# A change to a kernel

A Trainium2 kernel in raw Bass. Each change is traced through the code before it is run; then its result is given, and at the end why.

## The inputs

From the reference program:

~~~python
kernel_name = 'mk_flamingo_gated_d1_seqx_r2_437b8b'
~~~

The reference program's inputs, by name, type and shape:

~~~text
x: float32 [8, 1024, 512]
ctx_768: float32 [8, 1024, 384]
g_xattn: float32 [1]
g_ffn: float32 [1]
L0_xattn_Wq: float32 [512, 512]
L0_xattn_Wk: float32 [384, 512]
L0_xattn_Wv: float32 [384, 512]
L0_xattn_Wo: float32 [512, 512]
L0_xattn_bo: float32 [512]
L0_ffn_Wq: float32 [512, 512]
L0_ffn_bq: float32 [512]
L0_ffn_Wk: float32 [512, 512]
L0_ffn_bk: float32 [512]
L0_ffn_Wv: float32 [512, 512]
L0_ffn_bv: float32 [512]
L0_ffn_Wp: float32 [512, 512]
L0_ffn_bp: float32 [512]
L0_ffn_Wr: float32 [15, 512]
L0_ffn_br: float32 [15]
L0_ffn_Ws: float32 [2, 512]
L0_ffn_bs: float32 [2]
L0_ffn_temperature: float32 [16, 1, 1]
L0_ffn_query_embedding: float32 [16, 1, 32]
~~~

## The kernel

This version passes the check below. Parts that the changes do not touch are left out, as marked.

~~~python
from contextlib import ExitStack
import concourse.bass as bass
from concourse import mybir
F32 = mybir.dt.float32
F32R = mybir.dt.float32r
ACT = mybir.ActivationFunctionType
ALU = mybir.AluOpType
AX = mybir.AxisListType
B, N, DM, DC = 8, 1024, 512, 384
P = 128
TT = N // P
HALF = N // 2
NG = DM // P
STEPS = 2 * TT
EPS = 1e-5
NE = 15
GC = 18
SH = 16
TOPK = 3
AHEAD = 3
BANKS = 8
HALVES = 2 * NG
TURN = NG * STEPS
class Phase:
    def __init__(self, ffn):
        self.ffn = ffn
        self.D = 32 if ffn else 64
        self.G = P // self.D
        self.KC = (DM if ffn else DC) // P
        self.W = 4 if ffn else 0
        self.SCALE = float(self.D) ** -0.5
        self.SLOTS = 2 if ffn else 4
        self.MROW = 96 if ffn else 64
        self.NP = 10 if ffn else 7
        self.APART = 1 if ffn else 0
        self.UNITS = 2 * TT if ffn else TT
        self.SUM = 32 if ffn else 64
        self.AT = AT[ffn]
        self.first = B if ffn else 0
    def copies(self):
        if self.ffn:
            return [("q", "hi", 0, 0), ("k", "hi", 0, 1), ("q", "lo", 32, 0), ("k", "hi", 32, 1), ("q", "hi", 64, 0), ("k", "lo", 64, 1)]
        return [("q", "hi", 0, 0), ("k", "hi", 0, 2), ("q", "lo", 64, 0), ("k", "hi", 64, 2), ("q", "hi", 0, 1), ("k", "lo", 0, 3)]
    def score_passes(self):
        return [(1, 0)] if self.ffn else [(2, 0), (3, 1)]
    def m_stack(self):
        return 0 if self.ffn else 1
    def one_stack(self):
        return 1 if self.ffn else 3
    def chunks(self, kind):
        return self.KC if kind in ("pk", "vp") else NG
    def is_added(self, T):
        return 0 < T % TT < TT - self.APART
    def scores(self, T, e):
        return (TURN * B * PHASES[0].G if self.ffn else 0) + (T - TURN * self.first) * self.G + e + 1
    def adds(self, T, e):
        before = PHASES[0].adds(TURN * B - 1 - PHASES[0].APART, PHASES[0].G - 1) if self.ffn else 0
        t = T - TURN * self.first
        return before + (t // TT * (TT - 1 - self.APART) + t % TT - 1) * self.G + e + 1
    def ring(self, T, e):
        t = T - TURN * self.first
        return (t - t // TT - 1) * self.G + e
    def ring_prior(self, T, e):
        m = self.ring(T, e) - self.NP
        if T % TT == 0 or m < 0:
            return None
        s, head = divmod(m, self.G)
        return s + s // (TT - 1) + 1 + TURN * self.first, head
    def copied(self, g, e):
        return g // 2 + 1 if e < PHASES[0].G else (g - NG * B) // 2 + 1
AT = (dict(p=[2.5, 15.14, 35.81, 48.12], over=7.63, held=0, mx0=-7.37, mxn=12.3, ctx=[18.4, 40.15, 13.68], load=[19.73, 48.58], norm=[28.97, 50.99], turned=[27.96, 23.9], vp=[38.13, 3], out=[1.5, 1.69], xr=-21.46, split=38.75, off={"ad": -0.59, "ln": 0.31, "pka": -0.33, "pkl": -1.14, "s2": 5.61, "gt": -1.09, "sma": -2.26, "trl": 2.36, "l2": 0.99, "mx": 0.07, "tra": 0.09, "mxr": -0.9}),
      dict(p=[0.69, 18.6, 36, 50], over=6.09, held=0, mx0=-5.5, mxn=12.04, load=[51.51, 62.62], norm=[43.61, 30.7], turned=[30.5, 37.03], vp=[39, 3], out=[-1.13, 3.73], xr=-13.34, off={"trl": -0.94, "ad": -2.39, "tra": 1.65, "l2": 2.38, "cp": -4.87, "hsl": 0.44, "ev": -0.54, "ln": -0.9, "hs": -1.11, "sma": -1.35, "pqa": 1.36, "pkl": 0.75, "s3": 0.52, "pka": -0.28, "ssa": -0.53}))
PHASES = Phase(False), Phase(True)
def stage(j):
    return PHASES[j >= B]
BATCH_HAS = {kind: n for n, kinds in (
    (1, ("cl", "xl", "cx", "cxl", "ln", "la", "lb", "l2", "tr", "tra", "trl", "wv", "wo", "xr")), (2, ("gs", "ge", "gm")),
    (NG, ("wl", "pq", "pk", "pqa", "pka", "pql", "pkl", "ss", "ssa", "s2", "s3", "s3p", "sd", "mx", "mxr", "mc", "mt", "ml", "md", "vl")),
    (TT, ("vp", "vpe", "vs", "ol", "op", "ope", "xb", "st", "xq")), (HALVES, ("sm", "sma", "ev", "acc", "gt", "ga", "hs", "hsl", "hw")),
    (TURN, ("S", "ex", "ad", "PV"))) for kind in kinds}
def batch(it):
    return it[1] // BATCH_HAS[it[0]] if it[0] in BATCH_HAS else 0
class Plan:
    def __init__(self):
        self.work, self.step = {}, {}
        self.weights()
        for j in range(2 * B):
            self.load(j)
            for i in range(NG):
                self.project(NG * j + i)
                self.maxima(NG * j + i)
            self.values(j)
            self.attend(j)
            self.finish(j)
        self.change()
        self.items, self.banks = self.run()
    def add(self, item, engine, step, after=()):
        assert item not in self.work, item
        self.work[item] = (engine, after)
        self.step[item] = step + stage(batch(item)).AT["off"].get(item[0], 0)
# ... lines 101 to 118 left out
    def change(self):
        whole = PHASES[0].KC - 1
        used = [("vp", TT * B - 1, whole), ("pk", NG * B - 1, 1, whole)]
        at = TURN * (B - 1)
        self.add(("fi", 0), "sp", at + 28, used)
        self.add(("fb", 0), "dve", at + 28, [("fi", 0), ("cd", 0)])
        for i in range(2):
            last = STEPS * (NG * B - 1 + i) - 1
            self.add(("cz", i), "sp", last + 1, [("S", last, PHASES[0].G - 1)])
            self.add(("co", i), "sp", last + 1, [("cz", i)])
    def attend(self, j):
        ph, G = stage(j), stage(j).G
        for T in range(TURN * j, TURN * (j + 1)):
# ... lines 132 to 153 left out
            if jt == TT - 1:
                b = T + 1
                self.add(("sm", h), "pe", b, [("ad", T - ph.APART, G - 1), ("ex", T, G - 1), ("sm", h - 1)])
                self.add(("sma", h), "act", b + 0.3, [("sm", h), ("ev", h - 1)])
                self.add(("ev", h), "dve", b + 0.6, [("sma", h), ("PV", T), ("ev", h - 1), ("hw", h - 1)])
                if ph.ffn:
                    self.add(("gt", h), "pe", b + 1, [("ev", h), ("fb", 0)])
                    if h // 2 % NG < NG - 1:
                        self.add(("ga", h), "dve", b + 1.2, [("gt", h)])
                    else:
                        part = 2 * (h // HALVES) + h % 2
                        self.add(("gs", part), "dve", b + 1.2, [("gt", h)])
                        self.add(("ge", part), "act", b + 1.3, [("gs", part)])
                        self.add(("gm", part), "dve", b + 1.4, [("ge", part), ("ope", TT * j - 1)])
                self.add(("hs", h), "act", b + 1, [("ev", h)])
                self.add(("hsl", h), "dve", b + 1.2, [("hs", h), ("gt", h)])
                self.add(("hw", h), "sp", b + 1.5, [("hsl", h)])
    def project(self, g):
        ph, j = stage(g // NG), g // NG
        last_g, last_head = stage((g - 1) // NG), stage((g - 1) // NG).G - 1
        copied = [("sd", g - 1, last_head), ("mx", g - 1, last_g.UNITS - 1)]
        source = lambda kind, n: ("cxl", j, 2) if kind == "pk" and not ph.ffn else ("trl", j, n, NG - 1)
        at, over = ph.AT["p"][(g + 2) % NG] + (g - 2) // NG * TURN, ph.AT["over"]
        self.add(("wl", g), "sp", at - 3, [("pk", g - 1, 1, last_g.chunks("pk") - 1), ("pq", g - 1, 1, NG - 1)] + [("ws", i) for i in range(2)] + [("fs", 4 * NG - 1)] * ph.ffn)
        for i, (n, kind) in enumerate(((0, "pq"), (0, "pk"), (1, "pq"), (1, "pk"))):
            b, whole = at + i * over / 4, ph.chunks(kind)
            for c in range(whole):
                after = [(kind, g, n, c - 1)] if c else [("wl", g), ("sd", g - 1, last_head), source(kind, n)]
                self.add((kind, g, n, c), "pe", b + c * over / 4 / whole, after)
            b += over / 4
            done = [(kind, g, n, whole - 1), (kind + "a", g, n - 1), (kind + "a", g - 1, 1)]
            if kind == "pk" or not ph.ffn:
                self.add((kind + "a", g, n), "act", b, done + copied)
                self.add((kind + "l", g, n), "dve", b, [(kind + "a", g, n), (kind + "l", g, n - 1)])
                continue
            earlier = ("s2", g, 0) if n else ("s2", g - 1, 1)
            before = [("s3p", g - 1, n), ("pqa", g - 1, 1), earlier]
            before += [("vp", TT * B - 1, PHASES[0].KC - 1), ("pk", NG * B - 1, 1, PHASES[0].KC - 1)] if g == NG * B else []
            self.add(("pqa", g, n), "act", b, done + before)
            self.add(("ss", g, n), "pe", b + 0.1, [("pqa", g, n), ("fb", 0)])
            self.add(("ssa", g, n), "act", b + 0.2, [("ss", g, n), earlier])
            self.add(("s2", g, n), "dve", b + 0.3, [("ssa", g, n)])
            self.add(("s3", g, n), "act", b + 0.4, [("s2", g, n), ("s3", g, n - 1)] + copied)
            self.add(("s3p", g, n), "pool", b + 0.5, [("s3", g, n), ("s3p", g, n - 1)])
        last = "s3p" if ph.ffn else "pql"
        before = (g - 1) * STEPS - 1
        after = [(kind, g, n) for n in range(2) for kind in (last, "pkl")] + [("S", before, stage((g - 2) // NG).G - 1)]
        for e in range(ph.G):
            self.add(("sd", g, e), "sp", max(at + over, before) + 0.1 * e, after + [("sd", g - 1, last_head), ("sd", g, e - 1)] + [("co", g - NG * B)])
# ... lines 203 to 244 left out
        whole = ph.chunks("vp")
        freed = [("ws", w) for w in range(4)] if j == 0 else []
        before = ("op", TT * (j - 1) - 1, NG - 1) if j > 1 else ("vp", TT - 1, whole - 1)
# ... lines 248 to 259 left out
        whole = stage(j + 1).chunks("vp")
# ... lines 261 to 274 left out
    TILED = {"PV": "columns", "sm": "columns", "mx": "rows"}
    TAKES = {"pe": {"S": (0.456, 0.66), "S/f": (0.228, 0.43), "PV": (1, 1.25), "mx": (0.662, 0.77), "mx/f": (0.435, 0.545), "sm": (1.009, 1.13),
                    "sm/f": (1.854, 1.97), "tr": (0.41, 0.62), "mt": (0.08, 0.31), "ss": (0.87, 1.06), "gt": (0.81, 1.05),
                    "pq": (0.684, 0.885), "pk": (0.684, 0.885), "vp": (0.684, 0.885), "op": (0.684, 0.885)},
             "act": {"cx": (0.96, 1.06), "ex": (0.485, 0.6), "fh": (0.52, 0.63), "hs": (0.53, 0.63), "l2": (2.83, 2.92), "la": (0.6, 0.68),
                     "pka": (0.485, 0.6), "pka/f": (0.575, 0.68), "pqa": (0.485, 0.6), "pqa/f": (1.15, 1.27), "s3": (1.38, 1.48), "sma": (1.17, 1.26),
                     "ssa": (1.84, 1.93), "tra": (0.49, 0.6), "vpe": (0.5, 0.6), "wh": (2.3, 2.3), "ge": (0.17, 0.26), "ce": (0.5, 0.5)},
             "dve": {"ev": (2.06, 2.15), "ga": (0.15, 0.23), "hsl": (0.6, 0.69), "lb": (1.96, 2.04), "ln": (3, 3.08), "mc": (0.15, 0.25), "ml": (0.2, 0.28),
                     "mxr": (1.135, 1.22), "ope": (0.66, 0.75), "pkl": (0.6, 0.69), "pkl/f": (0.66, 0.75), "pql": (0.6, 0.69), "s2": (2.07, 2.15),
                     "trl": (0.6, 0.69), "vpe": (0.6, 0.69), "wlo": (2.25, 2.3), "fl": (0.6, 0.69), "ca": (1, 1), "cd": (1, 1), "fb": (1.2, 1.2), "gs": (0.9, 1.0), "gm": (2.6, 2.7)},
             "pool": {"ad": (1.24, 1.29), "cxl": (2.33, 2.37), "s3p": (1.24, 1.29), "xb": (1.24, 1.29)},
             "sp": {"cl": (1, 5.7), "xl": (1, 9.7), "wr": (1, 8.6), "ws": (2, 7.2), "fr": (1, 3), "fs": (2, 3), "ci": (8, 8), "fi": (3, 4), "cz": (1, 5.5),
                    "co": (4, 1.7), "wl": (4, 3.8), "wv": (2, 7.2), "wo": (2, 7.2), "vs": (1, 2.5), "vl": (1, 6.1), "hw": (2, 3), "ol": (1, 4.2),
                    "sd": (6, 6.6), "sd/f": (6, 3.5), "md": (1, 1.7), "xr": (4, 3.3), "st": (1, 3.5), "xq": (1, 3.3)}}
    ISSUE, SIGNAL, REFILL, ENTER, LEAVE = 0.62, 0.09, 0.107, 0.09, 0.11
    SHARED = ("hsl", "fl")
    def takes(self, it):
        engine = self.work[it][0]
        table, kind = self.TAKES[engine], it[0]
        busy, seen = table.get(kind + "/f" * stage(batch(it)).ffn) or table[kind]
        return (busy * self.ISSUE, busy * self.ISSUE + seen) if engine == "sp" else (busy, seen + self.SIGNAL * (engine != "pe"))
# ... lines 296 to 298 left out
        for it, (_, after) in work.items():
# ... lines 300 to 308 left out
        busy, freed, banks = [None] * BANKS, [float(i) for i in range(BANKS)], {}
        events, order, now, tiled = [], [], 0.0, None
        self.at = {}
        def some(kind, n):
            if n > 1:
                pairs = sorted((b for b in range(0, BANKS, 2) if not busy[b] and not busy[b + 1]), key=lambda b: max(freed[b:b + 2]))[:n // 2]
                return [x for b in pairs for x in (b, b + 1)] if len(pairs) == n // 2 else None
            empty = [b for b in range(BANKS) if not busy[b]]
            return [min(empty, key=lambda b: (not busy[b ^ 1], freed[b]))] if empty else None
# ... lines 318 to 371 left out
        self.end = now
        return order, banks
class Order:
    TAKER = {"tr": "trl", "pk": "pkl", "pq": "pql", "ss": "s2", "mt": "ml", "sm": "ev", "vp": "vpe", "op": "ope", "gt": "ga", "mx": "mxr", "S": "ex", "PV": "ev"}
    def __init__(self, items, banks):
        self.items = items
        self.bank = {unit: b if unit[0] == "mx" else b[0] for unit, b in banks.items()}
        pos = {it: i for i, it in enumerate(items)}
        self.before, first, ends, last = {}, {}, {}, [None] * BANKS
        for it in items:
            if it[0] not in self.TAKER:
                continue
            unit = self.unit(it)
            ends[unit] = it
            if unit in first:
                continue
            first[unit] = it
            self.before[unit] = list(dict.fromkeys(last[x] for x in banks[unit] if last[x]))
            for taker, mine in self.takers(unit, banks[unit]):
                for x in mine:
                    last[x] = taker
        self.first = first
        self.ends = {it for unit, it in ends.items() if unit[0] not in ("S", "acc")}
        self.full = {self.unit(it): n + 1 for n, it in enumerate(x for x in items if x in self.ends)}
        takers = {taker for unit in first for taker, _ in self.takers(unit, banks[unit])}
        counts, self.drained = {"act": 0, "dve": 0}, {}
        for it in items:
            if it in takers:
                if it[0] == "ex":
                    self.drained[it] = ("ex", stage(batch(it)).scores(*it[1:]))
                else:
                    engine = "act" if it[0] == "pqa" or (it[0] == "vpe" and not stage(batch(it)).ffn) else "dve"
                    counts[engine] += 1
                    self.drained[it] = (engine, counts[engine])
        for unit, prior in self.before.items():
            assert all(pos[x] < pos[first[unit]] for x in prior)
    @staticmethod
    def unit(it):
        if it[0] == "PV":
            return ("acc", it[1] // TT)
        return it[:2] if it[0] in ("vp", "op") else it[:3] if it[0] in ("pq", "pk") else it
    @staticmethod
    def takers(unit, banks):
        if unit[0] == "mx":
            return [(("mxr", *unit[1:], p), banks[2 * p:2 * p + 2]) for p in range(2)]
        if unit[0] == "acc":
            return [(("ev", unit[1]), banks)]
        if unit[0] == "gt" and unit[1] // 2 % NG == NG - 1:
            return [(("gm", 2 * (unit[1] // HALVES) + unit[1] % 2), banks)]
        kind = "pqa" if unit[0] == "pq" and stage(batch(unit)).ffn else Order.TAKER[unit[0]]
        return [((kind,) + unit[1:], banks)]
    def of(self, *kinds, stages=PHASES):
        return {it: n + 1 for n, it in enumerate(x for x in self.items if x[0] in kinds and stage(batch(x)) in stages)}
def attention(nc, x, x1, out, ctxT, weights, w_split, small):
    X, F = PHASES
    KC = X.KC
    NCOPY = 6 * 16
    with ExitStack() as ctx:
        sb = lambda name, shape, dt=F32: ctx.enter_context(nc.sbuf_tensor(name, shape, dt))
        made = []
        def sem(name):
            made.append(ctx.enter_context(nc.semaphore(name)))
            return made[-1]
        def earlier(*tensors):
            with ExitStack() as place:
                return [place.enter_context(nc.sbuf_tensor(name, shape, dt)) for name, shape, dt in tensors]
        xs_parts, = earlier(("xs_parts", [P, TT // 2, DM], F32R))
        xs = sb("xs", [P, TT // 2, DM])
        xT_hi = sb("xT_hi", [P, NG, N], F32R)
        xT_lo = sb("xT_lo", [P, NG, N], F32R)
        qb, sq, qy, more, bv, bo_f, blk, wg, top, glog, gsum, added_f = earlier(
            ("qb", [P, 2, HALF], F32), ("sq", [P, HALF], F32), ("qy", [P, HALF], F32), ("more", [P, F.NP - X.NP, HALF], F32), ("bv", [P, DM], F32),
            ("bo_f", [P, DM], F32), ("blk", [P, P], F32), ("wg", [P, NG, GC], F32), ("top", [P, TT // 2, 8], F32),
            ("glog", [P, 2, TT // 2, GC], F32), ("gsum", [P, 2, TT // 2], F32), ("added_f", [P, 4, HALF], F32))
        kv_hi = sb("kv_hi", [P, KC, N], F32R)
# ... lines 447 to 456 left out
        rn = sb("rn", [P, HALF])
        h_raw = sb("h_raw", [P, HALF])
        h_hi = sb("h_hi", [P, HALF], F32R)
        v_out = sb("v_out", [P, DM])
# ... lines 461 to 469 left out
        st = sb("st", [P, TT, 6])
        mv = sb("mv", [P, TT, 3])
        rs = sb("rs", [P, 4, TT])
        bq, bk = sb("bq", [P, NG]), sb("bk", [P, NG])
        emb, tau, et = sb("emb", [P, NG]), sb("tau", [P, NG]), sb("et", [P, NG])
        tmp = sb("tmp", [P, 3, NG])
        bg = sb("bg", [P, TT // 2, GC])
# ... lines 477 to 480 left out
        aux = ctx.enter_context(nc.psum_tensor("aux", [P, BANKS, HALF], F32))
        v_kept = nc.dram_tensor("v_kept", [2, NG, P, TT, P], F32).ap()
        h_kept = nc.dram_tensor("h_kept", [2, TT, P, 2, NG, P], F32).ap()
        def exp_buffer(T, e):
            ph = stage(T // TURN)
            if T % TT == 0:
                i = T // TT % 2 * ph.G + e
                return added[:, i, :] if i < 4 else added_f[:, i - 4, :]
            i = ph.ring(T, e) % ph.NP
            return probs[:, i, :] if i < X.NP else more[:, i - X.NP, :]
        c_gate, c_in, c_act, c_abs, c_dve, c_pool, c_ident = (sem(n) for n in ("c_gate", "c_in", "c_act", "c_abs", "c_dve", "c_pool", "c_ident"))
        f_in, f_ok, cleared = sem("f_in"), sem("f_ok"), [sem(f"cleared{i}") for i in range(2)]
# ... lines 493 to 502 left out
        h_stored, h_loaded = sem("h_stored"), [sem(f"h_loaded{i}") for i in range(2)]
# ... lines 504 to 510 left out
        emptied = {"act": sem("emptied_by_act"), "dve": sem("emptied_by_dve")}
        hi_ok = sem("hi_ok")
        sq_ok, y_ok, qs_ok, qlo_ok = (sem(n) for n in ("sq_ok", "y_ok", "qs_ok", "qlo_ok"))
        scored, probs_ok, weighed = sem("scored"), sem("probs_ok"), sem("weighed")
        added_ok = sem("added_ok")
        rinv_ok = sem("rinv_ok")
        h_hi_ok, h_lo_ok, biased = sem("h_hi_ok"), sem("h_lo_ok"), sem("biased")
        gates_in, gates_exp = sem("gates_in"), sem("gates_exp")
        maxima_ok = sem("maxima_ok")
        act_chain, dve_chain = sem("act_chain"), sem("dve_chain")
# ... lines 521 to 527 left out
        def wait_full(eng, *units):
            eng.wait_ge(aux_full, max(o.full[x] for x in units))
        drains = dict(emptied, ex=probs_ok)
        def wait_drained(eng, takers):
            for who, done in drains.items():
                counts = [n for by, n in (o.drained[x] for x in takers) if by == who]
                if counts:
                    eng.wait_ge(done, max(counts))
        def wait_emptied(eng, unit):
            (taker, _), = o.takers(unit, [])
            wait_drained(eng, [taker])
        def last_gates(part):
            return HALVES * (part // 2) + HALVES - 2 + part % 2
        def last_maxima(g):
            return ("mx", g, stage(g // NG).UNITS - 1)
        def wait_stacked(eng, g, heads):
            for e in heads:
                eng.wait_ge(stacked[g % 2][e], NCOPY * stage(g // NG).copied(g, e))
        def wait_rows(eng, g, e):
            eng.wait_ge(m_stacked[g % 2][e], 16 * stage(g // NG).copied(g, e))
        def rows(j, tiles, after=False):
            return ((x, x1, out)[stage(j).ffn + after])[j % B:j % B + 1].rearrange("a (t p) d -> p (a t) d", p=P)[:, tiles, :]
        with nc.Block() as block:
            @block.sync
            def _(sp):
                sp.dma_start(tg[:, 0:1], small["g_xattn"].partition_broadcast(P)).then_inc(c_gate, 16)
                sp.dma_start(tg[:, 1:2], small["g_ffn"].partition_broadcast(P)).then_inc(c_gate, 16)
                for it in sched:
# ... lines 556 to 581 left out
                    elif kind == "fr":
                        if g >= 2:
                            sp.wait_ge(fw_lo_ok, g - 1)
                        if g % NG == 0:
                            wait_full(sp, ("tr", g // NG + 1, 1, NG - 1))
                        sp.dma_start(xs[:, 3 * (g % 2), :], weights[4 + g // NG, g % NG * P:(g % NG + 1) * P, :]).then_inc(fw_in[g % 2], 16)
                    elif kind == "fs":
                        for part, ok in enumerate((fw_hi_ok, fw_lo_ok)):
                            sp.wait_ge(ok, g + 1)
                            sp.dma_start(w_split[4 + g // NG, part, :, g % NG, :], xs_parts[:, 1 + part, :].bitcast(F32)).then_inc(fw_stored, 16)
                    elif kind == "ci":
                        sp.dma_start(bo_x[:], small["bo_x"].partition_broadcast(P)).then_inc(c_in, 16)
                        for t in range(TT // 2):
                            sp.dma_start(bg[:, t, :], small["bg"].partition_broadcast(P)).then_inc(c_in, 16)
                        for dst, name in ((bq, "bq"), (bk, "bk"), (emb, "emb")):
                            sp.dma_start(dst[:], small[name]).then_inc(c_in, 16)
                        for e in range(F.G):
                            sp.dma_start(tau[e * F.D:(e + 1) * F.D, :], small["temp"][e].partition_broadcast(F.D)).then_inc(c_in, 16)
                    elif kind == "fi":
                        wait_full(sp, *last_of_x)
                        sp.dma_start(bv[:], small["bv"].partition_broadcast(P)).then_inc(f_in, 16)
                        sp.dma_start(bo_f[:], small["bo_f"].partition_broadcast(P)).then_inc(f_in, 16)
                        sp.dma_start(wg[:], small["wg"].rearrange("(k p) c -> p k c", p=P)).then_inc(f_in, 16)
                    elif kind == "cz":
                        last = STEPS * (NG * B - 1 + g) - 1
# ... lines 607 to 624 left out
                    elif kind in ("wv", "wo"):
# ... lines 626 to 635 left out
                        for part in range(2):
                            sp.dma_start(wvo[:, part].rearrange("p k g c -> p k (g c)").bitcast(F32), w_split[w, part]).then_inc(done, 16)
                    elif kind == "vs":
                        j, t = divmod(g, TT)
                        wait_emptied(sp, ("vp", g))
                        if j >= 2 and t == 0:
                            for i in range(2):
                                sp.wait_ge(v_loaded[i], 16 * (NG // 2) * (j - 1))
                        sp.dma_start(v_kept[j % 2, :, :, t, :].rearrange("g p c -> p g c"), v_out[:].rearrange("p (g c) -> p g c", g=NG)).then_inc(v_stored, 16)
                    elif kind == "vl":
                        j = g // NG
# ... lines 647 to 649 left out
                        sp.dma_start(v[:, g % 2], v_kept[j % 2, g % NG]).then_inc(v_loaded[g % 2], 16)
                    elif kind == "hw":
                        j, h = divmod(g, HALVES)
                        sp.wait_ge(h_lo_ok, g + 1)
                        if j >= 2 and h < 2:
                            for i in range(2):
                                sp.wait_ge(h_loaded[i], 16 * (TT // 2) * (j - 1))
                        for part, done in enumerate((h_hi[:].bitcast(F32), h_raw[:])):
                            sp.dma_start(h_kept[j % 2, h % 2 * TT // 2:(h % 2 + 1) * TT // 2, :, part, h // 2, :].rearrange("t p c -> p t c"),
                                         done.rearrange("p (t c) -> p t c", c=P)).then_inc(h_stored, 16)
                    elif kind == "ol":
                        j, t = divmod(g, TT)
                        sp.wait_ge(h_stored, 32 * (HALVES * (j + 1) - 1 + t // (TT // 2)))
                        if g >= 2:
                            wait_full(sp, ("op", g - 2))
# ... lines 665 to 719 left out
                def link(ins, to=c_pool):
                    done[0] += to is c_pool
                    ins.then_inc(to, 1)
                    pool.wait_ge(c_pool, done[0])
# ... lines 724 to 760 left out
            def _(pe):
                def bank(it):
                    unit = o.unit(it)
                    if o.first[unit] == it:
                        wait_drained(pe, o.before[unit])
                    return aux[:, o.bank[unit], :]
                def product(out, lhs, rhs, tiles, whole):
                    for k in tiles:
                        for i, (a, c) in enumerate(((0, 0), (0, 1), (1, 0))):
                            ins = pe.matmul(out, lhs(a, k), rhs(c, k), start=k == 0 and i == 0, stop=k == whole - 1 and i == 2)
                    return ins
                xT = (xT_hi, xT_lo)
                pe.wait_ge(c_ident, 1)
                def done(it, ins):
                    if it in o.ends:
                        ins.then_inc(aux_full, 1)
                for it in sched:
# ... lines 778 to 853 left out
                    elif kind == "PV":
                        T = it[1]
# ... lines 856 to 874 left out
                    elif kind == "gt":
                        h = it[1]
                        out = bank(it)
                        wait_emptied(pe, ("sm", h))
                        for t in range(TT // 2):
                            ins = pe.matmul(out[:, t * GC:(t + 1) * GC], h_raw[:, t * P:(t + 1) * P], wg[:, h // 2 % NG, :], start=True, stop=True)
                        done(it, ins)
# ... lines 882 to 890 left out
            def _(act):
                chain = [0]
                def link(ins):
                    chain[0] += 1
                    ins.then_inc(act_chain, 1)
                    act.wait_ge(act_chain, chain[0])
                def full(unit):
                    wait_full(act, unit)
                    return aux[:, o.bank[unit], :]
# ... lines 900 to 902 left out
                for it in sched:
# ... lines 904 to 992 left out
                    elif kind == "ex":
# ... lines 994 to 1011 left out
                        elif e == 0 and h == HALVES * B:
                            wait_full(act, ("sm", h - 2), ("sm", h - 1))
                        elif e == 0 and T % TT == 0 and h >= 2:
                            wait_full(act, ("sm", h - 2))
                        act.activation(exp_buffer(T, e), aux[:, o.bank["S", T, e], :], ACT.Exp, scale=ph.SCALE).then_inc(probs_ok, 1)
                    elif kind == "sma":
                        h = it[1]
                        src = full(("sm", h))
                        if h:
                            wait_emptied(act, ("sm", h - 1))
                        link(act.activation(rn[:], src, ACT.Ln))
                        act.activation(rn[:], rn[:], ACT.Exp, scale=-1.0).then_inc(rinv_ok, 1)
                    elif kind == "hs":
                        h = it[1]
                        wait_emptied(act, ("sm", h))
                        act.activation(h_hi[:], h_raw[:], ACT.Copy).then_inc(h_hi_ok, 1)
                    elif kind == "ge":
                        act.wait_ge(gates_in, it[1] + 1 - 2 * B)
                        logits = aux[:, o.bank["gt", last_gates(it[1])], 0:TT // 2 * GC]
                        act.activation(logits, logits, ACT.Exp).then_inc(gates_exp, 1)
            @block.vector
            def _(dve):
                chain = [0]
                def link(ins):
                    chain[0] += 1
                    ins.then_inc(dve_chain, 1)
                    dve.wait_ge(dve_chain, chain[0])
                def full(unit):
                    wait_full(dve, unit)
                    return aux[:, o.bank[unit], :]
                dve.memset(mv[:, :, 2], EPS)
                for it in sched:
                    kind, ph = it[0], stage(batch(it))
                    ffn, D, G = ph.ffn, ph.D, ph.G
                    if kind == "wlo":
                        w = it[1]
                        dve.wait_ge(w_hi_ok, w + 1)
                        if w >= 2:
                            dve.wait_ge(w_stored[w - 2], 32)
                        dve.tensor_tensor(w_lo[:, w % 2], w_raw[:], w_hi[:, w % 2].bitcast(F32), ALU.subtract).then_inc(w_lo_ok, 1)
                    elif kind == "fl":
                        c = it[1]
                        dve.wait_ge(fw_hi_ok, c + 1)
                        if c:
                            dve.wait_ge(fw_stored, 32 * c)
                        dve.tensor_tensor(xs_parts[:, 2, :], xs[:, 3 * (c % 2), :], xs_parts[:, 1, :].bitcast(F32), ALU.subtract).then_inc(fw_lo_ok, 1)
                    elif kind == "ca":
                        dve.wait_ge(c_in, 16 * (4 + TT // 2 + F.G))
                        dve.wait_ge(c_act, 1)
                        dve.tensor_scalar(bo_x[:], bo_x[:], tg[:, 0:1], None, ALU.mult).then_inc(c_dve, 1)
                        link(dve.tensor_scalar(tmp[:, 0], tau[:], -1.0, None, ALU.mult))
                        dve.tensor_tensor(tmp[:, 0], tau[:], tmp[:, 0], ALU.min).then_inc(c_abs, 1)
# ... lines 1064 to 1068 left out
                        link(dve.tensor_tensor(tau[:], tau[:], tmp[:, 2], ALU.add))
                        link(dve.tensor_tensor(et[:], emb[:], tau[:], ALU.mult))
                    elif kind == "fb":
                        dve.wait_ge(f_in, 48)
                        link(dve.memset(blk[:], 0.0))
                        for e in range(F.G):
                            dve.memset(blk[e * F.D:(e + 1) * F.D, e * F.D:(e + 1) * F.D], 1.0)
                        dve.tensor_scalar(bo_f[:], bo_f[:], tg[:, 1:2], None, ALU.mult).then_inc(f_ok, 1)
                    elif kind in ("ln", "lb"):
                        _, j, n = it
# ... lines 1079 to 1109 left out
                    elif kind in ("pkl", "pql"):
# ... lines 1111 to 1117 left out
                        else:
                            ins = dve.tensor_tensor(c["lo"][:, q], src, c["hi"][:, q].bitcast(F32), ALU.subtract)
                        ins.then_inc(emptied["dve"], 1)
                    elif kind == "s2":
                        _, g, n = it
                        src = full(("ss", g, n))
                        dve.wait_ge(y_ok, q_at["pqa", g, n])
                        wait_emptied(dve, ("pq", g, n))
                        link(dve.scalar_tensor_tensor(src, sq[:], -0.5, src, ALU.mult, ALU.mult))
                        link(dve.scalar_tensor_tensor(src, src, 1.5, qy[:], ALU.add, ALU.mult))
                        dve.tensor_tensor(qb[:, n], qb[:, n], src, ALU.mult).then_inc(emptied["dve"], 1)
                    elif kind == "vpe" and ffn:
                        t = it[1]
                        src = full(("vp", t))
                        dve.wait_ge(v_stored, 16 * t)
                        dve.tensor_tensor(v_out[:], src, bv[:], ALU.add).then_inc(emptied["dve"], 1)
                    elif kind == "mxr":
                        _, g, i, p = it
                        wait_full(dve, ("mx", g, i))
                        b = o.bank["mx", g, i][2 * p]
                        t, half = divmod(i, 2) if ffn else (i, p)
                        first = (2 * p if ffn else 0) * TT + t
                        dve.tensor_reduce(nm[:, half, first:first + 2 * TT - t:TT], aux[:, b:b + 2, :], axis=AX.X, op=ALU.max,
                                          negate=True).then_inc(emptied["dve"], 1)
                    elif kind == "mc":
                        g = it[1]
                        wait_drained(dve, [("mxr", g, ph.UNITS - 1, p) for p in range(2)])
                        if g:
                            wait_emptied(dve, ("mt", g - 1))
                        dve.tensor_reduce(least[:, 0:G * TT], nm[:, :, 0:G * TT].rearrange("p h t -> p t h"), axis=AX.X, op=ALU.min).then_inc(maxima_ok, 1)
                    elif kind == "ml":
                        g = it[1]
                        src = full(("mt", g))
                        if g:
                            for e in range(stage((g - 1) // NG).G):
                                wait_rows(dve, g - 1, e)
                        dve.tensor_copy(mrow[0:G * TT, :], src[0:G * TT, 0:P]).then_inc(emptied["dve"], 1)
                    elif kind == "hsl":
                        h = it[1]
                        dve.wait_ge(h_hi_ok, h + 1)
                        if ffn:
                            wait_full(dve, ("gt", h))
                        dve.tensor_tensor(h_raw[:].bitcast(F32R), h_raw[:], h_hi[:].bitcast(F32), ALU.subtract).then_inc(h_lo_ok, 1)
                    elif kind == "ev":
                        h = it[1]
                        src = full(("sm", h))
                        dve.wait_ge(rinv_ok, h + 1)
                        link(dve.scalar_tensor_tensor(src, src, -1.0, rn[:], ALU.mult, ALU.mult))
                        link(dve.scalar_tensor_tensor(rn[:], src, 2.0, rn[:], ALU.add, ALU.mult))
                        dve.wait_ge(weighed, (h + 1) * TT)
                        if h:
                            dve.wait_ge(h_stored, 32 * h)
                        dve.tensor_tensor(h_raw[:], aux[:, o.bank["acc", h], :], rn[:], ALU.mult).then_inc(emptied["dve"], 1)
                    elif kind == "ga":
                        h = it[1]
                        src = full(("gt", h))[:, 0:TT // 2 * GC].rearrange("p (t c) -> p t c", c=GC)
                        before = bg[:] if h // 2 % NG == 0 else glog[:, h % 2]
                        if h // 2 % NG:
                            wait_emptied(dve, ("gt", h - 2))
                        dve.tensor_tensor(glog[:, h % 2], src, before, ALU.add).then_inc(emptied["dve"], 1)
                    elif kind == "gs":
                        h = last_gates(it[1])
                        lg = full(("gt", h))[:, 0:TT // 2 * GC].rearrange("p (t c) -> p t c", c=GC)
                        wait_emptied(dve, ("gt", h - 2))
                        link(dve.tensor_tensor(lg, lg, glog[:, h % 2], ALU.add))
                        dve.tensor_reduce(gm[:, :, 0], lg[:, :, 0:NE], axis=AX.X, op=ALU.max)
# ... lines 1184 to 1219 left out
def build(nc, x, ctxT, weights, g_xattn, g_ffn, xattn_bo, bq, bk, bv, bp, wg, bg, temp, emb, out):
    w_split = nc.dram_tensor("w_split", [8, 2, P, NG, DM], F32).ap()
    x1 = nc.dram_tensor("x_after_xattn", [B, N, DM], F32).ap()
    attention(nc, x, x1, out, ctxT, weights, w_split,
              dict(g_xattn=g_xattn, g_ffn=g_ffn, bo_x=xattn_bo, bq=bq, bk=bk, bv=bv, bo_f=bp, wg=wg, bg=bg, temp=temp, emb=emb))
def kernel(**inputs):
# ... lines 1226 to 1230 left out
    channels = lambda v: np.ascontiguousarray(v.reshape(NG, P).T)
    zero = np.zeros(1, np.float32)
    arrays = {
        "x": a["x"],
        "ctxT": np.ascontiguousarray(a["ctx_768"].transpose(0, 2, 1)),
        "weights": np.stack([a["L0_xattn_Wq"], pad(a["L0_xattn_Wk"]), pad(a["L0_xattn_Wv"]), a["L0_xattn_Wo"],
                             a["L0_ffn_Wq"].T, a["L0_ffn_Wk"].T, a["L0_ffn_Wv"].T, a["L0_ffn_Wp"].T]),
        "g_xattn": a["g_xattn"], "g_ffn": a["g_ffn"], "xattn_bo": a["L0_xattn_bo"],
        "bq": channels(a["L0_ffn_bq"]), "bk": channels(a["L0_ffn_bk"]), "bv": a["L0_ffn_bv"], "bp": a["L0_ffn_bp"],
        "wg": np.concatenate([a["L0_ffn_Wr"].T, np.zeros((DM, 1), np.float32), a["L0_ffn_Ws"].T], axis=1),
        "bg": np.concatenate([a["L0_ffn_br"], zero, a["L0_ffn_bs"]]),
        "temp": np.ascontiguousarray(a["L0_ffn_temperature"].reshape(NG, NG).T),
# ... lines 1243 to 1246 left out
    for name, arr in arrays.items():
        arr = np.ascontiguousarray(arr)
        feed[f"in_{name}"] = arr
        args.append(nc.dram_tensor(f"in_{name}", arr.shape, mybir.dt.from_np(arr.dtype), kind="ExternalInput").ap())
    out = nc.dram_tensor("out", [B, N, DM], F32, kind="ExternalOutput").ap()
# ... lines 1252 to 1254 left out
~~~

## The check

Each version is built for the chip and then run in the instruction-level simulator with its race detector on. The run must end, and the outputs must be finite and agree with the reference within bounds. A version can fail by a data race, a semaphore race, a deadlock, NaN or inf, wrong values, a read of memory that it has not written, or a refusal by the build. The simulator fills memory that was never written with NaN and refuses most reads of bytes that still belong to an earlier tile.

## Change 1, to the kernel above

~~~diff
--- before.py
+++ after.py
@@ -76,7 +76,7 @@
 BATCH_HAS = {kind: n for n, kinds in (
     (1, ("cl", "xl", "cx", "cxl", "ln", "la", "lb", "l2", "tr", "tra", "trl", "wv", "wo", "xr")), (2, ("gs", "ge", "gm")),
     (NG, ("wl", "pq", "pk", "pqa", "pka", "pql", "pkl", "ss", "ssa", "s2", "s3", "s3p", "sd", "mx", "mxr", "mc", "mt", "ml", "md", "vl")),
-    (TT, ("vp", "vpe", "vs", "ol", "op", "ope", "xb", "st", "xq")), (HALVES, ("sm", "sma", "ev", "acc", "gt", "ga", "hs", "hsl", "hw")),
+    (TT, ("vp", "vpe", "vs", "ol", "op", "ope", "xb", "st", "xq")), (HALVES, ("sm", "sma", "ev", "acc", "gt", "ga", "hr", "hs", "hsl", "hw")),
     (TURN, ("S", "ex", "ad", "PV"))) for kind in kinds}
 def batch(it):
     return it[1] // BATCH_HAS[it[0]] if it[0] in BATCH_HAS else 0
@@ -155,9 +155,10 @@
                 b = T + 1
                 self.add(("sm", h), "pe", b, [("ad", T - ph.APART, G - 1), ("ex", T, G - 1), ("sm", h - 1)])
                 self.add(("sma", h), "act", b + 0.3, [("sm", h), ("ev", h - 1)])
-                self.add(("ev", h), "dve", b + 0.6, [("sma", h), ("PV", T), ("ev", h - 1), ("hw", h - 1)])
+                self.add(("ev", h), "dve", b + 0.6, [("sma", h), ("PV", T), ("ev", h - 1)])
                 if ph.ffn:
-                    self.add(("gt", h), "pe", b + 1, [("ev", h), ("fb", 0)])
+                    self.add(("hr", h), "act", b + 0.9, [("ev", h), ("gt", h - 1)])
+                    self.add(("gt", h), "pe", b + 1, [("hr", h), ("fb", 0)])
                     if h // 2 % NG < NG - 1:
                         self.add(("ga", h), "dve", b + 1.2, [("gt", h)])
                     else:
@@ -165,8 +166,8 @@
                         self.add(("gs", part), "dve", b + 1.2, [("gt", h)])
                         self.add(("ge", part), "act", b + 1.3, [("gs", part)])
                         self.add(("gm", part), "dve", b + 1.4, [("ge", part), ("ope", TT * j - 1)])
-                self.add(("hs", h), "act", b + 1, [("ev", h)])
-                self.add(("hsl", h), "dve", b + 1.2, [("hs", h), ("gt", h)])
+                self.add(("hs", h), "act", b + 1, [("ev", h), ("hr", h), ("hw", h - 1)])
+                self.add(("hsl", h), "dve", b + 1.2, [("hs", h)])
                 self.add(("hw", h), "sp", b + 1.5, [("hsl", h)])
     def project(self, g):
         ph, j = stage(g // NG), g // NG
@@ -276,10 +277,10 @@
     TAKES = {"pe": {"S": (0.456, 0.66), "S/f": (0.228, 0.43), "PV": (1, 1.25), "mx": (0.662, 0.77), "mx/f": (0.435, 0.545), "sm": (1.009, 1.13),
                     "sm/f": (1.854, 1.97), "tr": (0.41, 0.62), "mt": (0.08, 0.31), "ss": (0.87, 1.06), "gt": (0.81, 1.05),
                     "pq": (0.684, 0.885), "pk": (0.684, 0.885), "vp": (0.684, 0.885), "op": (0.684, 0.885)},
-             "act": {"cx": (0.96, 1.06), "ex": (0.485, 0.6), "fh": (0.52, 0.63), "hs": (0.53, 0.63), "l2": (2.83, 2.92), "la": (0.6, 0.68),
+             "act": {"cx": (0.96, 1.06), "ex": (0.485, 0.6), "fh": (0.52, 0.63), "hr": (0.53, 0.63), "hs": (0.53, 0.63), "l2": (2.83, 2.92), "la": (0.6, 0.68),
                      "pka": (0.485, 0.6), "pka/f": (0.575, 0.68), "pqa": (0.485, 0.6), "pqa/f": (1.15, 1.27), "s3": (1.38, 1.48), "sma": (1.17, 1.26),
                      "ssa": (1.84, 1.93), "tra": (0.49, 0.6), "vpe": (0.5, 0.6), "wh": (2.3, 2.3), "ge": (0.17, 0.26), "ce": (0.5, 0.5)},
-             "dve": {"ev": (2.06, 2.15), "ga": (0.15, 0.23), "hsl": (0.6, 0.69), "lb": (1.96, 2.04), "ln": (3, 3.08), "mc": (0.15, 0.25), "ml": (0.2, 0.28),
+             "dve": {"ev": (2.06, 2.15), "ga": (0.15, 0.23), "hsl": (0.6, 0.69), "hsl/f": (0.66, 0.75), "lb": (1.96, 2.04), "ln": (3, 3.08), "mc": (0.15, 0.25), "ml": (0.2, 0.28),
                      "mxr": (1.135, 1.22), "ope": (0.66, 0.75), "pkl": (0.6, 0.69), "pkl/f": (0.66, 0.75), "pql": (0.6, 0.69), "s2": (2.07, 2.15),
                      "trl": (0.6, 0.69), "vpe": (0.6, 0.69), "wlo": (2.25, 2.3), "fl": (0.6, 0.69), "ca": (1, 1), "cd": (1, 1), "fb": (1.2, 1.2), "gs": (0.9, 1.0), "gm": (2.6, 2.7)},
              "pool": {"ad": (1.24, 1.29), "cxl": (2.33, 2.37), "s3p": (1.24, 1.29), "xb": (1.24, 1.29)},
@@ -287,7 +288,7 @@
                     "co": (4, 1.7), "wl": (4, 3.8), "wv": (2, 7.2), "wo": (2, 7.2), "vs": (1, 2.5), "vl": (1, 6.1), "hw": (2, 3), "ol": (1, 4.2),
                     "sd": (6, 6.6), "sd/f": (6, 3.5), "md": (1, 1.7), "xr": (4, 3.3), "st": (1, 3.5), "xq": (1, 3.3)}}
     ISSUE, SIGNAL, REFILL, ENTER, LEAVE = 0.62, 0.09, 0.107, 0.09, 0.11
-    SHARED = ("hsl", "fl")
+    SHARED = ("fl",)
     def takes(self, it):
         engine = self.work[it][0]
         table, kind = self.TAKES[engine], it[0]
@@ -372,7 +373,7 @@
         self.end = now
         return order, banks
 class Order:
-    TAKER = {"tr": "trl", "pk": "pkl", "pq": "pql", "ss": "s2", "mt": "ml", "sm": "ev", "vp": "vpe", "op": "ope", "gt": "ga", "mx": "mxr", "S": "ex", "PV": "ev"}
+    TAKER = {"tr": "trl", "pk": "pkl", "pq": "pql", "ss": "s2", "mt": "ml", "sm": "ev", "vp": "vpe", "op": "ope", "gt": "ga", "mx": "mxr", "S": "ex", "PV": "hsl"}
     def __init__(self, items, banks):
         self.items = items
         self.bank = {unit: b if unit[0] == "mx" else b[0] for unit, b in banks.items()}
@@ -415,7 +416,7 @@
         if unit[0] == "mx":
             return [(("mxr", *unit[1:], p), banks[2 * p:2 * p + 2]) for p in range(2)]
         if unit[0] == "acc":
-            return [(("ev", unit[1]), banks)]
+            return [(("hsl", unit[1]), banks)]
         if unit[0] == "gt" and unit[1] // 2 % NG == NG - 1:
             return [(("gm", 2 * (unit[1] // HALVES) + unit[1] % 2), banks)]
         kind = "pqa" if unit[0] == "pq" and stage(batch(unit)).ffn else Order.TAKER[unit[0]]
@@ -439,8 +440,8 @@
         xs = sb("xs", [P, TT // 2, DM])
         xT_hi = sb("xT_hi", [P, NG, N], F32R)
         xT_lo = sb("xT_lo", [P, NG, N], F32R)
-        qb, sq, qy, more, bv, bo_f, blk, wg, top, glog, gsum, added_f = earlier(
-            ("qb", [P, 2, HALF], F32), ("sq", [P, HALF], F32), ("qy", [P, HALF], F32), ("more", [P, F.NP - X.NP, HALF], F32), ("bv", [P, DM], F32),
+        qb, sq, qy, more, h_lo, bo_f, blk, wg, top, glog, gsum, added_f = earlier(
+            ("qb", [P, 2, HALF], F32), ("sq", [P, HALF], F32), ("qy", [P, HALF], F32), ("more", [P, F.NP - X.NP, HALF], F32), ("h_lo", [P, HALF], F32R),
             ("bo_f", [P, DM], F32), ("blk", [P, P], F32), ("wg", [P, NG, GC], F32), ("top", [P, TT // 2, 8], F32),
             ("glog", [P, 2, TT // 2, GC], F32), ("gsum", [P, 2, TT // 2], F32), ("added_f", [P, 4, HALF], F32))
         kv_hi = sb("kv_hi", [P, KC, N], F32R)
@@ -470,7 +471,7 @@
         st = sb("st", [P, TT, 6])
         mv = sb("mv", [P, TT, 3])
         rs = sb("rs", [P, 4, TT])
-        bq, bk = sb("bq", [P, NG]), sb("bk", [P, NG])
+        bq, bk, bv = (sb(name, [P, NG]) for name in ("bq", "bk", "bv"))
         emb, tau, et = sb("emb", [P, NG]), sb("tau", [P, NG]), sb("et", [P, NG])
         tmp = sb("tmp", [P, 3, NG])
         bg = sb("bg", [P, TT // 2, GC])
@@ -514,7 +515,7 @@
         scored, probs_ok, weighed = sem("scored"), sem("probs_ok"), sem("weighed")
         added_ok = sem("added_ok")
         rinv_ok = sem("rinv_ok")
-        h_hi_ok, h_lo_ok, biased = sem("h_hi_ok"), sem("h_lo_ok"), sem("biased")
+        h_raw_ok, h_hi_ok, biased = sem("h_raw_ok"), sem("h_hi_ok"), sem("biased")
         gates_in, gates_exp = sem("gates_in"), sem("gates_exp")
         maxima_ok = sem("maxima_ok")
         act_chain, dve_chain = sem("act_chain"), sem("dve_chain")
@@ -593,13 +594,12 @@
                         sp.dma_start(bo_x[:], small["bo_x"].partition_broadcast(P)).then_inc(c_in, 16)
                         for t in range(TT // 2):
                             sp.dma_start(bg[:, t, :], small["bg"].partition_broadcast(P)).then_inc(c_in, 16)
-                        for dst, name in ((bq, "bq"), (bk, "bk"), (emb, "emb")):
+                        for dst, name in ((bq, "bq"), (bk, "bk"), (bv, "bv"), (emb, "emb")):
                             sp.dma_start(dst[:], small[name]).then_inc(c_in, 16)
                         for e in range(F.G):
                             sp.dma_start(tau[e * F.D:(e + 1) * F.D, :], small["temp"][e].partition_broadcast(F.D)).then_inc(c_in, 16)
                     elif kind == "fi":
                         wait_full(sp, *last_of_x)
-                        sp.dma_start(bv[:], small["bv"].partition_broadcast(P)).then_inc(f_in, 16)
                         sp.dma_start(bo_f[:], small["bo_f"].partition_broadcast(P)).then_inc(f_in, 16)
                         sp.dma_start(wg[:], small["wg"].rearrange("(k p) c -> p k c", p=P)).then_inc(f_in, 16)
                     elif kind == "cz":
@@ -650,11 +650,11 @@
                         sp.dma_start(v[:, g % 2], v_kept[j % 2, g % NG]).then_inc(v_loaded[g % 2], 16)
                     elif kind == "hw":
                         j, h = divmod(g, HALVES)
-                        sp.wait_ge(h_lo_ok, g + 1)
+                        wait_emptied(sp, ("acc", g))
                         if j >= 2 and h < 2:
                             for i in range(2):
                                 sp.wait_ge(h_loaded[i], 16 * (TT // 2) * (j - 1))
-                        for part, done in enumerate((h_hi[:].bitcast(F32), h_raw[:])):
+                        for part, done in enumerate((h_hi[:].bitcast(F32), h_lo[:].bitcast(F32) if ffn else h_raw[:])):
                             sp.dma_start(h_kept[j % 2, h % 2 * TT // 2:(h % 2 + 1) * TT // 2, :, part, h // 2, :].rearrange("t p c -> p t c"),
                                          done.rearrange("p (t c) -> p t c", c=P)).then_inc(h_stored, 16)
                     elif kind == "ol":
@@ -875,7 +875,7 @@
                     elif kind == "gt":
                         h = it[1]
                         out = bank(it)
-                        wait_emptied(pe, ("sm", h))
+                        pe.wait_ge(h_raw_ok, h + 1 - HALVES * B)
                         for t in range(TT // 2):
                             ins = pe.matmul(out[:, t * GC:(t + 1) * GC], h_raw[:, t * P:(t + 1) * P], wg[:, h // 2 % NG, :], start=True, stop=True)
                         done(it, ins)
@@ -1021,10 +1021,23 @@
                             wait_emptied(act, ("sm", h - 1))
                         link(act.activation(rn[:], src, ACT.Ln))
                         act.activation(rn[:], rn[:], ACT.Exp, scale=-1.0).then_inc(rinv_ok, 1)
-                    elif kind == "hs":
+                    elif kind in ("hr", "hs"):
                         h = it[1]
+                        src, bias = aux[:, o.bank["acc", h], :], bv[:, h // 2 % NG:h // 2 % NG + 1]
                         wait_emptied(act, ("sm", h))
-                        act.activation(h_hi[:], h_raw[:], ACT.Copy).then_inc(h_hi_ok, 1)
+                        if kind == "hr":
+                            if h > HALVES * B:
+                                wait_full(act, ("gt", h - 1))
+                            else:
+                                act.wait_ge(h_stored, 32 * h)
+                            act.activation(h_raw[:], src, ACT.Identity, bias=bias).then_inc(h_raw_ok, 1)
+                            continue
+                        if h:
+                            act.wait_ge(h_stored, 32 * h)
+                        if ffn:
+                            act.activation(h_hi[:], src, ACT.Identity, bias=bias).then_inc(h_hi_ok, 1)
+                        else:
+                            act.activation(h_hi[:], src, ACT.Copy).then_inc(h_hi_ok, 1)
                     elif kind == "ge":
                         act.wait_ge(gates_in, it[1] + 1 - 2 * B)
                         logits = aux[:, o.bank["gt", last_gates(it[1])], 0:TT // 2 * GC]
@@ -1056,7 +1069,7 @@
                             dve.wait_ge(fw_stored, 32 * c)
                         dve.tensor_tensor(xs_parts[:, 2, :], xs[:, 3 * (c % 2), :], xs_parts[:, 1, :].bitcast(F32), ALU.subtract).then_inc(fw_lo_ok, 1)
                     elif kind == "ca":
-                        dve.wait_ge(c_in, 16 * (4 + TT // 2 + F.G))
+                        dve.wait_ge(c_in, 16 * (5 + TT // 2 + F.G))
                         dve.wait_ge(c_act, 1)
                         dve.tensor_scalar(bo_x[:], bo_x[:], tg[:, 0:1], None, ALU.mult).then_inc(c_dve, 1)
                         link(dve.tensor_scalar(tmp[:, 0], tau[:], -1.0, None, ALU.mult))
@@ -1069,7 +1082,7 @@
                         link(dve.tensor_tensor(tau[:], tau[:], tmp[:, 2], ALU.add))
                         link(dve.tensor_tensor(et[:], emb[:], tau[:], ALU.mult))
                     elif kind == "fb":
-                        dve.wait_ge(f_in, 48)
+                        dve.wait_ge(f_in, 32)
                         link(dve.memset(blk[:], 0.0))
                         for e in range(F.G):
                             dve.memset(blk[e * F.D:(e + 1) * F.D, e * F.D:(e + 1) * F.D], 1.0)
@@ -1130,7 +1143,7 @@
                         t = it[1]
                         src = full(("vp", t))
                         dve.wait_ge(v_stored, 16 * t)
-                        dve.tensor_tensor(v_out[:], src, bv[:], ALU.add).then_inc(emptied["dve"], 1)
+                        dve.tensor_copy(v_out[:], src).then_inc(emptied["dve"], 1)
                     elif kind == "mxr":
                         _, g, i, p = it
                         wait_full(dve, ("mx", g, i))
@@ -1155,9 +1168,12 @@
                     elif kind == "hsl":
                         h = it[1]
                         dve.wait_ge(h_hi_ok, h + 1)
+                        whole = aux[:, o.bank["acc", h], :]
                         if ffn:
-                            wait_full(dve, ("gt", h))
-                        dve.tensor_tensor(h_raw[:].bitcast(F32R), h_raw[:], h_hi[:].bitcast(F32), ALU.subtract).then_inc(h_lo_ok, 1)
+                            ins = dve.scalar_tensor_tensor(h_lo[:], whole, bv[:, h // 2 % NG:h // 2 % NG + 1], h_hi[:].bitcast(F32), ALU.add, ALU.subtract)
+                        else:
+                            ins = dve.tensor_tensor(h_raw[:].bitcast(F32R), whole, h_hi[:].bitcast(F32), ALU.subtract)
+                        ins.then_inc(emptied["dve"], 1)
                     elif kind == "ev":
                         h = it[1]
                         src = full(("sm", h))
@@ -1165,9 +1181,8 @@
                         link(dve.scalar_tensor_tensor(src, src, -1.0, rn[:], ALU.mult, ALU.mult))
                         link(dve.scalar_tensor_tensor(rn[:], src, 2.0, rn[:], ALU.add, ALU.mult))
                         dve.wait_ge(weighed, (h + 1) * TT)
-                        if h:
-                            dve.wait_ge(h_stored, 32 * h)
-                        dve.tensor_tensor(h_raw[:], aux[:, o.bank["acc", h], :], rn[:], ALU.mult).then_inc(emptied["dve"], 1)
+                        whole = aux[:, o.bank["acc", h], :]
+                        dve.tensor_tensor(whole, whole, rn[:], ALU.mult).then_inc(emptied["dve"], 1)
                     elif kind == "ga":
                         h = it[1]
                         src = full(("gt", h))[:, 0:TT // 2 * GC].rearrange("p (t c) -> p t c", c=GC)
@@ -1236,7 +1251,7 @@
         "weights": np.stack([a["L0_xattn_Wq"], pad(a["L0_xattn_Wk"]), pad(a["L0_xattn_Wv"]), a["L0_xattn_Wo"],
                              a["L0_ffn_Wq"].T, a["L0_ffn_Wk"].T, a["L0_ffn_Wv"].T, a["L0_ffn_Wp"].T]),
         "g_xattn": a["g_xattn"], "g_ffn": a["g_ffn"], "xattn_bo": a["L0_xattn_bo"],
-        "bq": channels(a["L0_ffn_bq"]), "bk": channels(a["L0_ffn_bk"]), "bv": a["L0_ffn_bv"], "bp": a["L0_ffn_bp"],
+        "bq": channels(a["L0_ffn_bq"]), "bk": channels(a["L0_ffn_bk"]), "bv": channels(a["L0_ffn_bv"]), "bp": a["L0_ffn_bp"],
         "wg": np.concatenate([a["L0_ffn_Wr"].T, np.zeros((DM, 1), np.float32), a["L0_ffn_Ws"].T], axis=1),
         "bg": np.concatenate([a["L0_ffn_br"], zero, a["L0_ffn_bs"]]),
         "temp": np.ascontiguousarray(a["L0_ffn_temperature"].reshape(NG, NG).T),
~~~

### Trace

1. The diff, hunk by hunk.
- `BATCH_HAS`: `hr` joins the HALVES kinds.
- `attend`: `ev` loses `("hw", h-1)`. New `hr` (act) follows `ev(h)` and `gt(h-1)`, and `gt` follows `hr`. `hs` gains `hr(h)` and `hw(h-1)`. `hsl` loses `gt`.
- `TAKES`, `SHARED`: timing of `hr` and `hsl/f`, and `hsl` leaves SHARED.
- `Order.TAKER`, `takers`: the acc bank is released by `hsl`, not `ev`.
- Buffers: `h_lo` [P,512] F32R takes the overlaid place of the old `bv`. `bv` becomes its own [P,4].
- Semaphores: `h_lo_ok` is replaced by `h_raw_ok`.
- `ci`/`fi`: the bv DMA moves, so the c_in constant gains 1 and f_in goes from 48 to 32.
- `hw`: waits for acc emptied and stores `h_lo` in the ffn stage.
- `gt`: waits for `h_raw_ok`.
- act: `hr` writes h_raw, and `hs` reads acc in PSUM.
- dve: `vpe` copies without bias, `hsl` reads acc, and `ev` scales acc in place.
- host: bv is laid out by channels.

2. Constant loads. `ci` issues bo_x 1, bg 4, bq/bk/bv/emb 4 and tau 4, which is 13 DMAs, or 208. The wait is `16 * (5 + 4 + 4)` = 208. `fi` issues bo_f and wg, 32, and `fb` waits for 32. `channels` gives [128,4], which is the shape of `bv`. ACT reads bv first at h = 64, after waiting for `ev(64)` on DVE. DVE ran `ca` with its full c_in wait before `cd` and `fb`, provided `cd` follows `ca` (that edge is left out). `ev(64)` comes long after, so the DMA is ordered before the read.

3. Algebra of the bias. Formerly v + bv was weighted by probabilities whose normalised sum is 1. Now acc·rn + bv is formed. acc has channels on partitions and tokens on the free axis, and half h belongs to group `h // 2 % NG`. h=64 gives column 0, h=66 column 1, h=71 column 3, and h=127 column 3. Row p of column g is bv[128g+p], the same channel that `v_out`'s `(g c)` view stores. Does rn normalise closely enough? `ev` refines it: rn·(2 − sum·rn), one Newton step. The values agree up to rounding.

4. Count of `emptied["dve"]`. `takers` returns `ev(h)` for sm and `hsl(h)` for acc. Both are in the drained set with engine dve, so each takes one count. `ev` increments on its last instruction, and `hsl` increments once through `ins.then_inc` in both branches. Before, `ev` was the taker of both units and counted once, and `hsl` used its own semaphore. Each count has exactly one increment, all from DVE in program order.

5. Bank life of acc. Can PE overwrite acc(h) before `hs` and `hsl` read it? The next unit's first matmul runs `wait_drained(pe, o.before[unit])`, which now contains `hsl(h)`. `hsl` waits for `h_hi_ok >= h+1`, signalled by `hs(h)`, and `hr(h)` lies before `hs(h)` on ACT. So all three readers precede reuse. `run`, which allocates banks, is partly left out. The printed assert in `Order` compares it against the same takers, and nothing printed frees acc at `ev`.

6. Collisions inside the bank. `ev` waits `weighed >= (h+1)*8`; at h=0 that is 8, at h=127 it is 1024, all PV of that half. Then DVE writes acc. `hr` and `hs` run `wait_emptied(act, ("sm", h))`, the completion of that write. `hsl` starts only after `hs` completes. PE, DVE, ACT, DVE are in sequence. The Trainium skill on PSUM makes any two engines on one bank and quadrant an error, reads included; the chain above closes it.

7. Operands. `ev`'s last instruction reads one PSUM and one SBUF tensor and writes fp32 PSUM. `hsl` in ffn takes whole (PSUM), a [P,1] scalar and h_hi (SBUF): one PSUM tensor input. The second Newton instruction is linked before rn is read. ACTIVATE with a [128,1] bias is legal with PSUM input. `(whole + bv) - h_hi` leaves the low part of exactly what `hs` rounded.

8. h_hi and the low part in stage one. Without the `h_stored` wait in `ev`, can a write overtake the DMA of `hw(h-1)`? h=1: `hs` waits for 32, both DMAs of hw(0). h=63: 2016. `hsl` writes h_raw after `h_hi_ok`, so it inherits that order. `ev` itself no longer writes h_raw. `hw(h)` cannot add to h_stored before `hsl(h)`, so 32*h has one meaning.

9. h_raw in ffn. `hr(64)` waits `h_stored >= 2048`, all stage-one stores. `hr(65)` waits for `gt(64)` full; h=127 waits for `gt(126)`. The ffn hw and hsl read no h_raw, so PE is its only reader. `gt(h)` waits `h_raw_ok >= h-63`: 1 at h=64, 64 at h=127. Does removing PE's wait on `sm(h)` lose wg? ACT waited for `ev(h)` before signalling, and DVE waited f_in in `fb` before that, as `ss` already requires `fb`.

10. h_lo. Its bytes overlay stage-one tensors, as the old bv's did, with the same 2048 bytes per partition, so later offsets in the overlay stay. `fi` waits for `last_of_x`, `fb` waits for f_in, and only then does DVE write h_lo in `hsl(64)`. The DMA removed from `fi` took no ordering with it. Later writes follow `hs(h)`'s h_stored wait. `hw` reads it after `("acc", g)` is emptied, which is `hsl`'s count. The new `bv` elsewhere holds 16 bytes a partition.

11. Deadlock. `hr(64)` waits for hw(63), yet its plan edges name only `ev(64)` and `gt(63)`, and the latter does not exist. Could ACT's order put `hr(64)` ahead of `hs(63)`? hs(63) has nominal place b+1, and hr(64) lies 8 steps later and follows ev(64), sm(64) and the whole next half. Its shift is 0. An inversion would need `hs(63)` to slip by more than a whole half, and the printed steps give no cause. For other h, `hs(h)` carries `hw(h-1)` and `hr(h)` carries `gt(h-1)`, matching the runtime waits.

12. Names. `ffn` is used in the SP and ACT branches. Its assignment there is in left-out lines, as is any further use of `h_lo_ok`. `("hr", h)` as a missing item in stage one resembles `("gt", h)` before; the filter lies in lines left out.

13. Weighing. No printed line leaves an access open. The riskiest new access is DVE's in-place write of acc followed by ACT's reads, closed by `wait_emptied(act, ("sm", h))`, with reuse closed by `hsl` in `o.before`. The remaining doubt is the scheduler's handling of the longer bank hold and the unlisted edge of `hr(64)`. The forecast is a pass.

Verdict before the run: it passes the check (chance of passing: 84 in 100).

### Result

The version passed the check. It also gave the right result on a Trainium2 chip.

## Why change 1 passed

A near version failed with a data race:

~~~text
PsumBankConflict: PSUM bank conflict (core 0): DVE READ(aux) and the earlier Activation READ(aux) both use PSUM bank 6, partitions 0-31, and nothing orders them: the earlier instruction is Activation instruction #1743 and engine DVE is only synchronized with Activation instructions through #1741.
Prior Instruction I-46102 : ACT Activation wait:S[h_stored]>=2048 out=[dt.float32@h_raw_set:[[512, 128], [1, 512]]] in=[dt.float32@aux_set+3072:[[4096, 128], [1, 512]], dt.float32@bv_set:[[4, 128], [1, 1]], 1, 0] func=ActivationFunctionType.Identity  update:S[h_raw_ok]++1
[cut]
~~~

From that version to this one:

~~~diff
--- before.py
+++ after.py
@@ -167,5 +167,5 @@
                         self.add(("ge", part), "act", b + 1.3, [("gs", part)])
                         self.add(("gm", part), "dve", b + 1.4, [("ge", part), ("ope", TT * j - 1)])
-                self.add(("hs", h), "act", b + 1, [("ev", h), ("hw", h - 1)])
+                self.add(("hs", h), "act", b + 1, [("ev", h), ("hr", h), ("hw", h - 1)])
                 self.add(("hsl", h), "dve", b + 1.2, [("hs", h)])
                 self.add(("hw", h), "sp", b + 1.5, [("hsl", h)])
~~~

The easiest place to break was acc's new second ACT reader. In the ffn stage both `hr` and `hs` read `aux[:, o.bank["acc", h], :]`. `hsl` then reads it too, and as `hsl` is now the taker in `takers`, its count frees the bank. `hsl` waits only for `h_hi_ok`, which `hs` signals. That wait covers `hr` only if `hr(h)` comes before `hs(h)` on ACT. The plan edge `("hr", h)` in `self.add(("hs", h), "act", b + 1, [("ev", h), ("hr", h), ("hw", h - 1)])` fixes that order.

The near version differs only by that edge. Its message names the ACT Identity read into `h_raw`, which waits `h_stored>=2048`. 32 * 64 = 2048, so this is `hr(64)`, instruction #1743, while DVE was synchronized only through #1741. The DVE reader is likely `hsl(64)` and #1741 likely `hs(64)`, scheduled ahead of `hr(64)`.

The deciding rule, that unordered accesses by two engines to one PSUM bank and quadrant conflict even when both read, is in the message and in the Trainium skill's PSUM page. That page measured the hardware error for such overlaps. The near version was not run on a chip.

The trace in hindsight. The forecast was right. Step 5 decided it: "`hr(h)` lies before `hs(h)` on ACT". It did not quote the plan edge that makes this so. Step 13 ranked `ev`'s in-place write as riskiest, while the near run broke at the `hr`/`hsl` pair.

Step 11 is false in "hr(64) lies 8 steps later": `hs(63)` stands at b + 1 and `hr(64)` at b + 8 + 0.9, both with shift 0, so 7.9. Hence "more than a whole half" is also false, as 7.9 is less than 8.

Steps 2, 5, 10, 11 and 12 rested partly on left-out lines: the `cd` edge, `run`, `last_of_x`, the scheduler, `ffn` and the item filter. The pass settles the doubts about bank hold and `hr(64)` for the schedule built.

To carry over. When a second reader of a PSUM bank is added on an engine whose other reader alone signals the next engine, check that the schedule places the new reader before the signalling one.
